# GpSimd's share of the state-times-C products in the scan, and the hand-over from C row to padding mask

A Trainium2 kernel in raw Bass, reviewed for correctness before it was run.

## The reference

~~~python
import numpy as np
import jax
import jax.numpy as jnp
def _softmax(x, axis=-1):
    return jax.nn.softmax(x, axis=axis)
def _gelu(x):
    return jax.nn.gelu(x, approximate=True)
def _silu(x):
    return jax.nn.silu(x)
def _sigmoid(x):
    return jax.nn.sigmoid(x)
def _layernorm(x, axis=-1, eps=1e-05):
    m = jnp.mean(x, axis=axis, keepdims=True)
    v = jnp.var(x, axis=axis, keepdims=True)
    return (x - m) / jnp.sqrt(v + eps)
def _scatter_add(tgt, idx, src, axis=0):
    return tgt.at[idx].add(src)
def _segment_sum(src, seg, n):
    return jax.ops.segment_sum(src, seg, n)
kernel_name = 'mk_decoder_postln_d1_seqx_r8_bbde1d'
def setup_inputs(seed: int=0):
    np.random.seed(seed)
    _w = jnp.asarray
    def _rec_inputs():
        import jax
        import jax.numpy as jnp
        _rk = jax.random.key(seed)
        x = -0.0002928 + 1 * jax.random.normal(jax.random.fold_in(_rk, 1), (32, 128, 128), jnp.float32)
        _lenS = 128 - jax.random.randint(jax.random.fold_in(_rk, 7), (32,), 0, max(1, 128 // 4) + 1, jnp.int32)
        _lenS2 = 128 - jax.random.randint(jax.random.fold_in(_rk, 8), (32,), 0, max(1, 128 // 4) + 1, jnp.int32)
        _ctx_1024P = jax.random.normal(jax.random.fold_in(_rk, 11), (32, 16, 128), jnp.float32)
        _ctx_1024c = jax.random.dirichlet(jax.random.fold_in(_rk, 511), 0.3 * jnp.ones((16,), jnp.float32), (32, 128))
        _ctx_1024t = jnp.einsum('bsk,bkd->bsd', _ctx_1024c, _ctx_1024P)
        _ctx_1024t = _ctx_1024t * jax.lax.rsqrt(jnp.mean(jnp.square(_ctx_1024t)) + 1e-12) * 0.953939
        ctx_1024 = -1.39393e-06 + 0.999914 * (_ctx_1024t + 0.3 * jax.random.normal(jax.random.fold_in(_rk, 611), (32, 128, 128), jnp.float32))
        _validS = jnp.arange(128)[None, :] < _lenS[:, None]
        _validS2 = jnp.arange(128)[None, :] < _lenS2[:, None]
        _causal = jnp.tril(jnp.ones((128, 128), dtype=bool))
        mask_BxS2_if1 = jnp.where(jnp.ones((32, 128), dtype=bool), 1, 0).astype(jnp.int32)
        return (x, ctx_1024, mask_BxS2_if1)
    x, ctx_1024, mask_BxS2_if1 = _rec_inputs()
    def _L0_attn_setup():
        import jax, jax.numpy as jnp
        import numpy as np
        B_, L_, DIM_, DIN_, N_, DTR_, DCONV_ = (2, 256, 128, 256, 16, 64, 4)
        def _ssm_scan(deltaA, deltaB_u):
            def combine(e1, e2):
                a1, b1 = e1
                a2, b2 = e2
                return (a2 * a1, a2 * b1 + b2)
            _, hs = jax.lax.associative_scan(combine, (deltaA, deltaB_u), axis=1)
            return hs
        key = jax.random.key(seed)
        ks = jax.random.split(key, 7)
        s = 0.02
        inp = {'x': jax.random.normal(ks[0], (B_, L_, DIM_), dtype=jnp.float32), 'W_in': jax.random.normal(ks[1], (DIM_, 2 * DIN_), dtype=jnp.float32) * s, 'conv_w': jax.random.normal(ks[2], (DIN_, 1, DCONV_), dtype=jnp.float32) * s, 'conv_b': jnp.zeros((DIN_,), dtype=jnp.float32), 'W_x': jax.random.normal(ks[3], (DIN_, DTR_ + 2 * N_), dtype=jnp.float32) * s, 'W_dt': jax.random.normal(ks[4], (DTR_, DIN_), dtype=jnp.float32) * s, 'b_dt': jnp.zeros((DIN_,), dtype=jnp.float32), 'W_out': jax.random.normal(ks[5], (DIN_, DIM_), dtype=jnp.float32) * s, 'A_log': jnp.log(jnp.broadcast_to(jnp.arange(1, N_ + 1, dtype=jnp.float32), (DIN_, N_))), 'D': jnp.ones((DIN_,), dtype=jnp.float32)}
        return inp
    _L0_attn_all = _L0_attn_setup()
    _L0_attn_in = {k: v for k, v in _L0_attn_all.items() if k in ('W_in', 'conv_w', 'conv_b', 'W_x', 'W_dt', 'b_dt', 'W_out', 'A_log', 'D')}
    del _L0_attn_all
    def _L0_xattn_setup():
        import jax, jax.numpy as jnp
        import numpy as np
        D_MODEL = 128
        N_HEADS = 16
        HEAD_DIM = D_MODEL // N_HEADS
        ROPE_BASE = 10000.0
        def apply_rope(x):
            b, s, h, d = x.shape
            h_half = d // 2
            theta = 1.0 / ROPE_BASE ** (jnp.arange(0, d, 2, dtype=jnp.float32) / d)
            idx_theta = jnp.arange(s, dtype=jnp.float32)[:, None] * theta[None, :]
            cos = jnp.cos(idx_theta)[None, :, None, :]
            sin = jnp.sin(idx_theta)[None, :, None, :]
            xs = x.reshape(b, s, h, h_half, 2)
            x0, x1 = (xs[..., 0], xs[..., 1])
            out = jnp.stack((x0 * cos - x1 * sin, x1 * cos + x0 * sin), axis=-1)
            return out.reshape(b, s, h, d)
        key = jax.random.key(seed)
        ks = jax.random.split(key, 8)
        B, S, D = (2, 256, D_MODEL)
        scale = 0.02
        return {'Q': jax.random.normal(ks[0], (B, S, D), dtype=jnp.float32), 'K': jax.random.normal(ks[1], (B, S, D), dtype=jnp.float32), 'V': jax.random.normal(ks[2], (B, S, D), dtype=jnp.float32), 'attention_mask': jnp.ones((B, S), dtype=jnp.int32), 'Wq': jax.random.normal(ks[3], (D, D), dtype=jnp.float32) * scale, 'Wk': jax.random.normal(ks[4], (D, D), dtype=jnp.float32) * scale, 'Wv': jax.random.normal(ks[5], (D, D), dtype=jnp.float32) * scale, 'Wo': jax.random.normal(ks[6], (D, D), dtype=jnp.float32) * scale, 'bo': jax.random.normal(ks[7], (D,), dtype=jnp.float32) * scale}
    _L0_xattn_all = _L0_xattn_setup()
    _L0_xattn_in = {k: v for k, v in _L0_xattn_all.items() if k in ('Wq', 'Wk', 'Wv', 'Wo', 'bo')}
    del _L0_xattn_all
    def _L0_ffn_setup():
        import jax, jax.numpy as jnp
        import numpy as np
        JITTER_EPS = 0.01
        def phi_routing(logits, jitter_eps=JITTER_EPS):
            m, sel = jax.lax.top_k(logits, 2)
            T, E = logits.shape
            m1 = m[:, :1]
            factor1 = jnp.maximum(jnp.abs(logits), m1)
            mask1 = (m1 - logits) / factor1 > 2.0 * jitter_eps
            p1 = jax.nn.softmax(jnp.where(mask1, -jnp.inf, logits), axis=-1)
            mult1 = jnp.take_along_axis(p1, sel[:, :1], axis=-1)
            m2 = m[:, 1:2]
            factor2 = jnp.maximum(jnp.abs(logits), m2)
            mask2 = (m2 - logits) / factor2 > 2.0 * jitter_eps
            drop_top1 = jnp.arange(E)[None, :] == sel[:, :1]
            p2 = jax.nn.softmax(jnp.where(mask2 | drop_top1, -jnp.inf, logits), axis=-1)
            mult2 = jnp.take_along_axis(p2, sel[:, 1:2], axis=-1)
            return (jnp.concatenate([mult1, mult2], axis=-1), sel)
        key = jax.random.key(seed)
        k = jax.random.split(key, 5)
        B, S, H, F, E = (1, 64, 128, 512, 8)
        return {'hidden_states': jax.random.normal(k[0], (B, S, H), jnp.float32), 'gate_w': jax.random.normal(k[1], (E, H), jnp.float32) * 0.02, 'w1': jax.random.normal(k[2], (E, F, H), jnp.float32) * 0.02, 'w2': jax.random.normal(k[3], (E, H, F), jnp.float32) * 0.02, 'w3': jax.random.normal(k[4], (E, F, H), jnp.float32) * 0.02}
    _L0_ffn_all = _L0_ffn_setup()
    _L0_ffn_in = {k: v for k, v in _L0_ffn_all.items() if k in ('gate_w', 'w1', 'w2', 'w3')}
    del _L0_ffn_all
    return {'x': x, 'ctx_1024': ctx_1024, 'mask_BxS2_if1': mask_BxS2_if1, 'L0_attn_W_in': _L0_attn_in['W_in'], 'L0_attn_conv_w': _L0_attn_in['conv_w'], 'L0_attn_conv_b': _L0_attn_in['conv_b'], 'L0_attn_W_x': _L0_attn_in['W_x'], 'L0_attn_W_dt': _L0_attn_in['W_dt'], 'L0_attn_b_dt': _L0_attn_in['b_dt'], 'L0_attn_W_out': _L0_attn_in['W_out'], 'L0_attn_A_log': _L0_attn_in['A_log'], 'L0_attn_D': _L0_attn_in['D'], 'L0_xattn_Wq': _L0_xattn_in['Wq'], 'L0_xattn_Wk': _L0_xattn_in['Wk'], 'L0_xattn_Wv': _L0_xattn_in['Wv'], 'L0_xattn_Wo': _L0_xattn_in['Wo'], 'L0_xattn_bo': _L0_xattn_in['bo'], 'L0_ffn_gate_w': _L0_ffn_in['gate_w'], 'L0_ffn_w1': _L0_ffn_in['w1'], 'L0_ffn_w2': _L0_ffn_in['w2'], 'L0_ffn_w3': _L0_ffn_in['w3']}
def reference(x, ctx_1024, mask_BxS2_if1, L0_attn_W_in, L0_attn_conv_w, L0_attn_conv_b, L0_attn_W_x, L0_attn_W_dt, L0_attn_b_dt, L0_attn_W_out, L0_attn_A_log, L0_attn_D, L0_xattn_Wq, L0_xattn_Wk, L0_xattn_Wv, L0_xattn_Wo, L0_xattn_bo, L0_ffn_gate_w, L0_ffn_w1, L0_ffn_w2, L0_ffn_w3):
    import jax
    import jax.numpy as jnp
    def _L0_attn_ref(x, W_in, conv_w, conv_b, W_x, W_dt, b_dt, W_out, A_log, D):
        import jax, jax.numpy as jnp
        import numpy as np
        B_, L_, DIM_, DIN_, N_, DTR_, DCONV_ = (2, 256, 128, 256, 16, 64, 4)
        def _ssm_scan(deltaA, deltaB_u):
            def combine(e1, e2):
                a1, b1 = e1
                a2, b2 = e2
                return (a2 * a1, a2 * b1 + b2)
            _, hs = jax.lax.associative_scan(combine, (deltaA, deltaB_u), axis=1)
            return hs
        b, l, dim = x.shape
        d_in, n = A_log.shape
        dt_rank = W_dt.shape[0]
        d_conv = conv_w.shape[-1]
        xr = x @ W_in
        xs, res = (xr[..., :d_in], xr[..., d_in:])
        xc = jax.lax.conv_general_dilated(xs.transpose(0, 2, 1), conv_w, (1,), [(d_conv - 1, 0)], dimension_numbers=('NCH', 'OIH', 'NCH'), feature_group_count=d_in) + conv_b[None, :, None]
        u = jax.nn.silu(xc.transpose(0, 2, 1))
        x_dbl = u @ W_x
        delta = jax.nn.softplus(x_dbl[..., :dt_rank] @ W_dt + b_dt)
        Bm = x_dbl[..., dt_rank:dt_rank + n]
        Cm = x_dbl[..., dt_rank + n:]
        A = -jnp.exp(A_log)
        deltaA = jnp.exp(delta[..., None] * A)
        deltaB_u = delta[..., None] * Bm[:, :, None, :] * u[..., None]
        hs = _ssm_scan(deltaA, deltaB_u)
        y = jnp.einsum('bldn,bln->bld', hs, Cm) + u * D
        y = y * jax.nn.silu(res)
        return y @ W_out
    def _L0_xattn_ref(Q, K, V, attention_mask, Wq, Wk, Wv, Wo, bo):
        import jax, jax.numpy as jnp
        import numpy as np
        D_MODEL = 128
        N_HEADS = 16
        HEAD_DIM = D_MODEL // N_HEADS
        ROPE_BASE = 10000.0
        def apply_rope(x):
            b, s, h, d = x.shape
            h_half = d // 2
            theta = 1.0 / ROPE_BASE ** (jnp.arange(0, d, 2, dtype=jnp.float32) / d)
            idx_theta = jnp.arange(s, dtype=jnp.float32)[:, None] * theta[None, :]
            cos = jnp.cos(idx_theta)[None, :, None, :]
            sin = jnp.sin(idx_theta)[None, :, None, :]
            xs = x.reshape(b, s, h, h_half, 2)
            x0, x1 = (xs[..., 0], xs[..., 1])
            out = jnp.stack((x0 * cos - x1 * sin, x1 * cos + x0 * sin), axis=-1)
            return out.reshape(b, s, h, d)
        b, s, d = Q.shape
        q = (Q @ Wq.T).reshape(b, s, N_HEADS, HEAD_DIM)
        k = (K @ Wk.T).reshape(b, s, N_HEADS, HEAD_DIM)
        v = (V @ Wv.T).reshape(b, s, N_HEADS, HEAD_DIM)
        q = apply_rope(q)
        k = apply_rope(k)
        scores = jnp.einsum('bnhd,bmhd->bhnm', q, k) / jnp.sqrt(jnp.float32(HEAD_DIM))
        pad = (attention_mask != 0)[:, None, None, :]
        scores = jnp.where(pad, scores, -jnp.inf)
        causal = jnp.tril(jnp.ones((s, s), dtype=bool))[None, None]
        scores = jnp.where(causal, scores, -jnp.inf)
        attn = jax.nn.softmax(scores, axis=-1)
        out = jnp.einsum('bhnm,bmhd->bnhd', attn, v).reshape(b, s, d)
        return out @ Wo.T + bo
    def _L0_ffn_ref(hidden_states, gate_w, w1, w2, w3):
        import jax, jax.numpy as jnp
        import numpy as np
        JITTER_EPS = 0.01
        def phi_routing(logits, jitter_eps=JITTER_EPS):
            m, sel = jax.lax.top_k(logits, 2)
            T, E = logits.shape
            m1 = m[:, :1]
            factor1 = jnp.maximum(jnp.abs(logits), m1)
            mask1 = (m1 - logits) / factor1 > 2.0 * jitter_eps
            p1 = jax.nn.softmax(jnp.where(mask1, -jnp.inf, logits), axis=-1)
            mult1 = jnp.take_along_axis(p1, sel[:, :1], axis=-1)
            m2 = m[:, 1:2]
            factor2 = jnp.maximum(jnp.abs(logits), m2)
            mask2 = (m2 - logits) / factor2 > 2.0 * jitter_eps
            drop_top1 = jnp.arange(E)[None, :] == sel[:, :1]
            p2 = jax.nn.softmax(jnp.where(mask2 | drop_top1, -jnp.inf, logits), axis=-1)
            mult2 = jnp.take_along_axis(p2, sel[:, 1:2], axis=-1)
            return (jnp.concatenate([mult1, mult2], axis=-1), sel)
        B, S, H = hidden_states.shape
        E = w1.shape[0]
        x = hidden_states.reshape(-1, H)
        logits = x @ gate_w.T
        routing_weights, selected = phi_routing(logits)
        T = x.shape[0]
        wte = jnp.zeros((T, E), x.dtype).at[jnp.arange(T)[:, None], selected].add(routing_weights)
        out = jnp.zeros_like(x)
        for e in range(E):
            h = jax.nn.silu(x @ w1[e].T) * (x @ w3[e].T)
            out = out + wte[:, e:e + 1] * (h @ w2[e].T)
        return out.reshape(B, S, H)
    x = _layernorm(x + _L0_attn_ref(x, L0_attn_W_in, L0_attn_conv_w, L0_attn_conv_b, L0_attn_W_x, L0_attn_W_dt, L0_attn_b_dt, L0_attn_W_out, L0_attn_A_log, L0_attn_D), axis=-1)
    x = _layernorm(x + _L0_xattn_ref(x, ctx_1024, ctx_1024, mask_BxS2_if1, L0_xattn_Wq, L0_xattn_Wk, L0_xattn_Wv, L0_xattn_Wo, L0_xattn_bo), axis=-1)
    x = _layernorm(x + _L0_ffn_ref(x, L0_ffn_gate_w, L0_ffn_w1, L0_ffn_w2, L0_ffn_w3), axis=-1)
    return x
_drawn_inputs = setup_inputs
def setup_inputs(seed=0):
    import zlib
    import numpy as np
    out = dict(_drawn_inputs(seed))
    spreads = {'L0_attn_conv_b': (0.0, 0.8), 'L0_attn_b_dt': (0.0, 0.8), 'L0_attn_D': (1.0, 0.6)}
    factors = {'L0_attn_W_in': 8.0,
     'L0_attn_conv_w': 8.0,
     'L0_attn_W_x': 8.0,
     'L0_attn_W_dt': 8.0,
     'L0_attn_W_out': 8.0,
     'L0_attn_A_log': 8.0,
     'L0_xattn_Wq': 8.0,
     'L0_xattn_Wk': 8.0,
     'L0_xattn_bo': 2.673,
     'L0_ffn_gate_w': 3.985,
     'L0_ffn_w1': 3.483,
     'L0_ffn_w2': 3.47,
     'L0_ffn_w3': 3.468}
    for name, (base, spread) in spreads.items():
        noise = np.random.default_rng([zlib.crc32(name.encode()), seed]).standard_normal(out[name].shape)
        drawn = base * np.exp(spread * noise) if base else spread * noise
        out[name] = jnp.asarray(drawn.astype(out[name].dtype))
    for name, factor in factors.items():
        out[name] = (out[name] * factor).astype(out[name].dtype)
    return out
~~~

## The kernel before

This version failed with a data race:

~~~text
RaceCondition: Single-core race (core 0)
WRITE(pad) without proper synchronization with prior op WRITE(pad) which is Activation instruction #68, but this WRITE is only synchronized with Activation instructions through #67.
Prior Instruction I-1211 : ACT Activation wait:S[hcp_sb]>=R[Activation_tmp_1208] out=[dt.float32@pad_set:[[512, 128], [1, 512]]] in=[dt.float32@quad_set+512:[[2048, 128], [1, 512]], 0, 1, 0] func=ActivationFunctionType.Copy  update:S[c_sb]++1
Current Instruction I-610 :  PL TensorScalarPtr out=[dt.float32@pad_set:[[512, 128], [1, 512]]] in=[dt.int32@mask_b_set:[[512, 128], [1, 512]], 0, -1000000000000000000000000000000] op0=AluOpType.is_equal reverse0=False op1=AluOpType.mult reverse1=False apply_transpose=False is_tensor_scalar_addr=False is_scalar_tensor_tensor=False is_tensor_tensor_scan=False negate_second_output=False  update:S[pad_sb]++1
~~~

Parts that the change does not touch are left out, as marked.

~~~python
import concourse.bass as bass
from concourse import mybir
from contextlib import ExitStack
F32 = mybir.dt.float32
BF16 = mybir.dt.bfloat16
I32 = mybir.dt.int32
U32 = mybir.dt.uint32
ALU = mybir.AluOpType
ACT = mybir.ActivationFunctionType
AX = mybir.AxisListType
P = 128
B, L, D = 32, 128, 128
S = 4
G = B // S
T = S * L
DIN, NST, DTR, KCONV = 256, 16, 64, 4
H, HD = 16, 8
AHEAD = 3
E, F = 8, 512
FC = F // P
STRIDE = B * L + P
NT = (2 * B * L + E * (P - 1)) // P + 1
NT += -NT % 8
ROW = D + 2
EPS = 1e-5
NEG = -1e30
RESET = 1e25
ROUTER_LINKS, GAPS, CHOSEN = 24, 7, 11
ON_POOL = (1, 5, 9, 13)
NDVE = NST - len(ON_POOL)
def by_dve(n):
    return sum(i not in ON_POOL for i in range(n + 1))
def by_pool(n):
    return sum(i in ON_POOL for i in range(n + 1))
def build(nc, a, out):
    ctx = ExitStack()
    with ctx:
        def sb(name, shape, dt=F32):
            return ctx.enter_context(nc.sbuf_tensor(name, shape, dt))
        def sem(name):
            return ctx.enter_context(nc.semaphore(name))
# ... lines 42 to 159 left out
        t_row = sb("t_row", [P, NT + 8])
        j128 = sb("j128", [P, NT + 8])
        table = sb("table", [P, 2, NT + 8], I32)
        free = qk[:, :, :].rearrange("p i t -> p (i t)")
        xs = free[:, 0:4 * ROW].rearrange("p (b d) -> p b d", b=4)
        xsT = free[:, 4 * ROW:4 * ROW + 2 * P].rearrange("p (b n) -> p b n", b=2)
        sl = zabs
        gg = zpos
        gT = delta[:, :, :].rearrange("p b (c n) -> p b c n", c=FC)
        ys = aoT[:, 0:4 * D].rearrange("p (b d) -> p b d", b=4)
        spare = sb("spare", [P, 8])
        place = sb("place", [P, 8])
        dest = sb("dest", [P, 8], I32)
        yk = [x[:, :, :].rearrange("p k (s d) -> p (k s) d", s=S) for x in (du, u, sres, zabs)]
        acc = (sx, pT[:, 0])
        fstats = pT[:, 1, 0, 0:2 * S * 6].rearrange("p (b s k) -> p b s k", b=2, k=6)
        fmv = pT[:, 1, 1, 0:2 * S * 2].rearrange("p (b s k) -> p b s k", b=2, k=2)
        frstd = pT[:, 1, 2, 0:2 * S].rearrange("p (b s) -> p b s", b=2)
        fin = (x1, x1b)
        bank = [ctx.enter_context(nc.psum_tensor(f"bank{i}", [P, 512], F32)) for i in (0, 1)]
        quad = ctx.enter_context(nc.psum_tensor("quad", [P, 4, 512], F32))
        bank += [quad[:, i] for i in range(4)]
        pair = ctx.enter_context(nc.psum_tensor("pair", [P, 2, 512], F32))
        bank += [pair[:, i] for i in range(2)]
        bank = [b if i > 1 else b[:, :] for i, b in enumerate(bank)]
        y_ps = quad[:, 2:4]
        xg = nc.dram_tensor("xg", (E * STRIDE + P, ROW), F32, kind="Internal").ap()
        y2 = nc.dram_tensor("y2", (2 * B * L + (NT + 1) * P, D), F32, kind="Internal").ap()
        y2r = y2[0:2 * B * L, :].rearrange("(g s t k) d -> g t s (k d)", s=S, t=L, k=2)
        names = """passed w_load w_later w13_load pool_const dve_const act_const
        x_load ctx_load mask_load w2_load xT_ps xT_sb conv_ps res_ps u_sb sres_sb bc_ps dtl_ps bc_hi bc_res1 bc_mid_s bc3_sb dtl_sb
        z_ps zabs_sb zexp_sb softp delta_sb du_sb delta_set
        b_ps b_sb bu_sb a_ps h_sb c_ps c_sb hc_sb hcp_sb y_sum yg_sb o_ps
        ln_sum ln_stat ln_var ln_log ln_rstd x1_sb x1b_sb ln_part x1T_ps x1T_sb cT_ps cT_sb proj_ps v_ps v_sb rot_sb qk_sb k_heads_sb
        pad_sb mask_sb s_ps s_max s_neg p_sb rden_sb pn_sb pT_ps pT_sb pT3_sb pv_ps ao_own_sb aoT_sb wo_ps
        x2_sb x2T_ps x2T_sb lg_ps route gexp_sb rank_ps pos_sb scat x2_sent
        tail tail_store table_sb table_link
        xs_load0 xs_load1 xs_load2 xs_load3 xsT_ps xsT_sb up_ps silu_sb gate_sb gT_ps gT_sb y_ps_s y_sb place_sb dest_sb y_out0 y_out1 y_out2 y_out3
        yk_load0 yk_load1 yk_load2 yk_load3 acc_s f_sum f_stat f_var f_log f_rstd fin_sb fin_rest fin_store0 fin_store1""".split()
        s = {n: sem(n) for n in names}
        xr = a["x"].rearrange("(g s) t d -> g t s d", s=S)
        cr = a["ctx_1024"].rearrange("(g s) t d -> g t s d", s=S)
        mr = a["mask"].rearrange("(g t) -> g t", t=T)
        outr = out.rearrange("(g s) t d -> g t s d", s=S)
        block = ctx.enter_context(nc.Block())
        W_LOADS, W_LATER = [], []
        def load(dst, src):
            W_LOADS.append((dst, src))
        def load_later(dst, src):
            W_LATER.append((dst, src))
        load(w_in[:, :], a["W_in"])
        load(conv_taps, a["conv_w"].partition_broadcast(P))
        load(conv_b[:, :], a["conv_b"])
        load(w_dtl[:, :, :], a["W_x"][:, :, 0:DTR])
        for r in range(3):
            load(w_bc[:, :, r, :], a["W_x"][:, :, DTR:DTR + 2 * NST])
        load(w_dt[:, :], a["W_dt"])
        load(b_dt[:, :], a["b_dt"])
        load_later(w_out[:, :, :], a["W_out"])
        load(a_log[:, :, :], a["A_log"])
        load(d_col[:, :], a["D"])
        for dst, n in ((wqT, "WqT"), (wqrT, "WqrT"), (wkT, "WkT"), (wkrT, "WkrT"), (wvT, "WvT"), (woT, "WoT")):
            load_later(dst[:, :], a[n])
        load_later(bo_b[:, :], a["bo"].partition_broadcast(P))
        load_later(rope[:, :, :], a["rope"])
        load_later(gate_wT[:, :], a["gate_wT"])
        NW, NL = len(W_LOADS), len(W_LATER)
        def early(eng, which):
            for n in which.split():
                eng.sem_inc(s[n], 16 if n in ("fin_store0", "fin_store1") else 1)
        def plain(eng):
            eng.sem_inc(s["passed"], 1)
        @block.sync
        def _(sp):
            early(sp, "fin_store0 fin_store1")
            sp.dma_start(xn[:, :, :], xr[0]).then_inc(s["x_load"], 16)
            for dst, src in W_LOADS[::2]:
                sp.dma_start(dst, src).then_inc(s["w_load"], 16)
            for dst, src in W_LATER:
                sp.dma_start(dst, src).then_inc(s["w_later"], 16)
            def group_in(g, dst, src, count):
                sp.dma_start(dst[:, :, :], src[bass.ds(g, 1)].rearrange("g t s d -> (g t) s d")).then_inc(s[count], 16)
            def mask_in(g):
                sp.dma_start(mask_b[:, :], mr[bass.ds(g, 1)].rearrange("a t -> (a t)").partition_broadcast(P)).then_inc(s["mask_load"], 16)
            group_in(0, cn, cr, "ctx_load")
            mask_in(0)
            for dst, src in ((w1, a["w1T"]), (w3, a["w3T"])):
                sp.dma_start(dst[:, :, :], src).then_inc(s["w13_load"], 16)
            with sp.Fori(0, G - 1) as g:
                sp.wait_ge(s["cT_ps"], g + 1)
                plain(sp)
                group_in(g + 1, cn, cr, "ctx_load")
                sp.wait_ge(s["ln_sum"], 1 + g * 2 + 1)
                plain(sp)
                group_in(g + 1, xn, xr, "x_load")
                sp.wait_ge(s["pad_sb"], 1 + g + 1)
                plain(sp)
                mask_in(g + 1)
            sp.wait_ge(s["pv_ps"], G * 4 * S)
            sp.dma_start(w2, a["w2T"]).then_inc(s["w2_load"], 16)
            sp.wait_ge(s["tail"], 1)
            for e in range(E):
                r = sp.value_load(tail_i[0:1, e:e + 1], min_val=0, max_val=E * STRIDE - P)
                sp.dma_start(xg[bass.ds(r, P), :], zrow[:, :]).then_inc(s["tail_store"], 16)
            sp.dma_start(xg[E * STRIDE:, :], zrow[:, :]).then_inc(s["tail_store"], 16)
            sp.wait_ge(s["table_sb"], 1)
            sp.wait_ge(s["scat"], G * 2 * S * 16)
            sp.wait_ge(s["tail_store"], (E + 1) * 16)
            def rows_in(j, b):
                r = sp.value_load(table[0:1, 1, bass.ds(j, 1)], min_val=0, max_val=E * STRIDE)
                sp.dma_start(xs[:, b, :], xg[bass.ds(r, P), :]).then_inc(s[f"xs_load{b}"], 16)
            for j in range(4):
                rows_in(j, j)
            for j in range(3):
                sp.wait_ge(s["xsT_ps"], 1 + j + 1)
                sp.wait_ge(s["dest_sb"], j + 1)
                rows_in(j + 4, j)
            with sp.Fori(0, NT // 4) as it:
                for b in range(4):
                    j = it * 4 + b
                    sp.wait_ge(s["xsT_ps"], 1 + j + 4)
                    plain(sp)
                    sp.wait_ge(s["dest_sb"], j + 4)
                    plain(sp)
                    rows_in(j + 7, (b + 3) % 4)
            def results_in(g, b):
                sp.dma_start(yk[b].rearrange("p (s k) d -> p s (k d)", k=2), y2r[bass.ds(g, 1)].rearrange("g t s d -> (g t) s d")).then_inc(s[f"yk_load{b}"], 16)
            def store(g, b):
                for n in ("fin_sb", "fin_rest"):
                    sp.wait_ge(s[n], (g + 1) * (S // 2))
                    if not isinstance(g, int):
                        plain(sp)
                sp.dma_start(outr[bass.ds(g, 1)].rearrange("g t s d -> (g t) s d"), fin[b][:, :, :]).then_inc(s[f"fin_store{b}"], 16)
            for b in range(4):
                sp.wait_ge(s[f"y_out{b}"], NT // 4 * 16)
            for b in range(4):
                results_in(b, b)
            with sp.Fori(0, G // 4 - 1) as it:
                for b in range(4):
                    store(4 * it + b, b % 2)
                    results_in(4 * it + b + 4, b)
            for b in range(4):
                store(G - 4 + b, b % 2)
            for b in range(2):
                sp.wait_ge(s[f"fin_store{b}"], 16 + 16 * (G // 2))
        @block.gpsimd
        def _(pool):
            g_ = nc.gpsimd
            early(pool, "pad_sb delta_sb bu_sb x2_sent")
            cs = [0]
            def link(ins):
                cs[0] += 1
                ins.then_inc(s["pool_const"], 1)
                pool.wait_ge(s["pool_const"], cs[0])
            link(g_.memset(ident[:, :], 0.0))
            link(g_.affine_select(out=ident[:, :], in_=ident[:, :], compare_op=ALU.not_equal, fill=1.0, base=0,
                                  pattern=[[-1, P]], channel_multiplier=1))
            link(g_.memset(causal[:, :], 0.0))
            link(g_.affine_select(out=causal[:, :], in_=causal[:, :], compare_op=ALU.is_ge, fill=NEG, base=0,
                                  pattern=[[-1, L]], channel_multiplier=1))
            link(g_.memset(ones_b[:, :], 1.0))
            link(g_.affine_select(out=tri[:, :], in_=ones_b[:, :], compare_op=ALU.is_gt, fill=0.0, base=0,
                                  pattern=[[1, P]], channel_multiplier=-1))
            link(g_.memset(zrow[:, :], 0.0))
            link(g_.iota(zrow[:, D:D + 1], pattern=[[1, 1]], base=2 * B * L, channel_multiplier=1, allow_small_or_imprecise_dtypes=True))
            link(g_.memset(zrow[:, D + 1:D + 2], -1.0))
            link(g_.memset(xT[:, :, :], 0.0))
            link(g_.memset(eps_col[:, :], EPS))
            link(g_.memset(one_col[:, :], 1.0))
            link(g_.memset(ones8[:, :], 1.0))
            link(g_.iota(iota8[:, :], pattern=[[1, E]], base=0, channel_multiplier=0, allow_small_or_imprecise_dtypes=True))
            link(g_.iota(base[:, :], pattern=[[STRIDE, E]], base=0, channel_multiplier=0, allow_small_or_imprecise_dtypes=True))
            link(g_.iota(erow[:, :], pattern=[[STRIDE, E]], base=0, channel_multiplier=0, allow_small_or_imprecise_dtypes=True))
            link(g_.iota(tok2[:, :], pattern=[[2 * L, S]], base=0, channel_multiplier=2, allow_small_or_imprecise_dtypes=True))
            link(g_.iota(k128[:, :], pattern=[[P, B]], base=0, channel_multiplier=0, allow_small_or_imprecise_dtypes=True))
            link(g_.iota(jrow[:, :], pattern=[[1, NT + 8]], base=0, channel_multiplier=0, allow_small_or_imprecise_dtypes=True))
            def times_c(g, n):
                pool.wait_ge(s["h_sb"], 1 + g * 2 * NST + 2 * n + 2)
                pool.wait_ge(s["c_sb"], g * len(ON_POOL) + by_pool(n))
                pool.wait_ge(s["y_sum"], 1 + g * NST + max(0, n - 2))
                g_.tensor_tensor(hc[:, n % 3], hst[:, n % 3], c_row[:, :].unsqueeze(1).broadcast_to((P, 2, T)),
                                 ALU.mult).then_inc(s["hcp_sb"], 1)
            def work(g):
                pool.wait_ge(s["softp"], g + 1)
                pool.wait_ge(s["a_ps"], 1 + g * 2 * NST)
                g_.tensor_tensor(delta[:, :, :], zpos[:, :, :], zabs[:, :, :], ALU.add).then_inc(s["delta_sb"], 1)
                pool.wait_ge(s["delta_sb"], 1 + g + 1)
                g_.tensor_tensor(du[:, :, :], delta[:, :, :], u[:, :, :], ALU.mult).then_inc(s["du_sb"], 1)
                pool.wait_ge(s["du_sb"], g + 1)
                plain(pool)
                for h in range(2):
                    last = g_.memset(delta[:, h, :].rearrange("p (s t) -> p s t", s=S)[:, :, 0:1], RESET)
                    last.then_inc(s["delta_set"], 1)
                for n in range(NST):
                    pool.wait_ge(s["b_sb"], 1 + g * NST + n + 1)
                    pool.wait_ge(s["h_sb"], 1 + g * 2 * NST + max(0, 2 * n - 4))
                    g_.tensor_tensor(bu[:, n % 3], du[:, :, :], b_row[:, n % AHEAD, :].unsqueeze(1).broadcast_to((P, 2, T)),
                                     ALU.mult).then_inc(s["bu_sb"], 1)
                    if n - 3 in ON_POOL:
                        times_c(g, n - 3)
                pool.wait_ge(s["mask_load"], g * 16 + 16)
                plain(pool)
                g_.tensor_scalar(pad[:, :], mask_b[:, :], 0.0, NEG, ALU.is_equal, ALU.mult).then_inc(s["pad_sb"], 1)
                pool.wait_ge(s["pad_sb"], 1 + g + 1)
                pool.wait_ge(s["s_ps"], 1 + g * 8)
                g_.tensor_tensor(mbias[:, :, :], pad[:, :].rearrange("p (s t) -> p s t", s=S),
                                 causal[:, :].unsqueeze(1).broadcast_to((P, S, L)), ALU.add).then_inc(s["mask_sb"], 1)
                for i in (1, 0):
                    pool.wait_ge(s["rot_sb"], g * 4 + 4 - 2 * i)
                    g_.tensor_tensor(qk[:, i, :], rot[:, 2 * i, :], rot[:, 2 * i + 1, :], ALU.add).then_inc(s["qk_sb"], 1)
                pool.wait_ge(s["x1_sb"], g * S + S)
                pool.wait_ge(s["ln_sum"], 1 + g * 2)
                g_.tensor_tensor(x1b[:, :, :], x1[:, :, :], bo_b[:, :].unsqueeze(1).broadcast_to((P, S, D)), ALU.add).then_inc(s["x1b_sb"], 1)
            def scatter(g):
                pool.wait_ge(s["pos_sb"], 1 + g + 1)
                plain(pool)
                for t in range(S):
                    for k in range(2):
                        pool.indirect_dma_start(xg[:, :], bass.IndirectOffsetOnAxis(ap=pos[:, t, k:k + 1], axis=0),
                                                x2[:, t, :], None).then_inc(s["scat"], 16)
                pool.wait_ge(s["scat"], (g + 1) * 2 * S * 16)
                pool.sem_inc(s["x2_sent"], 1)
            pool.wait_ge(s["w_later"], 16 * NL)
            work(0)
            with pool.Fori(1, G) as g:
                work(g)
                scatter(g - 1)
            scatter(G - 1)
            with pool.Fori(0, NT // 8) as it:
                for b in range(8):
                    pool.wait_ge(s["y_sb"], 1 + it * 8 + b + 1)
                    plain(pool)
                    pool.indirect_dma_start(y2[:, :], bass.IndirectOffsetOnAxis(ap=dest[:, b:b + 1], axis=0),
                                            ys[:, b % 4, :], None).then_inc(s[f"y_out{b % 4}"], 16)
            with pool.Fori(0, G // 2) as it:
                for b in range(2):
                    pool.wait_ge(s["f_rstd"], 2 * it + b + 1)
                    plain(pool)
                    pool.wait_ge(s[f"fin_store{b}"], 16 + it * 16)
                    plain(pool)
                    for t in range(S // 2, S):
                        g_.tensor_scalar(fin[b][:, t, :], acc[b][:, t, :], fmv[:, b, t, 0:1], frstd[:, b, t:t + 1],
                                         ALU.subtract, ALU.mult).then_inc(s["fin_rest"], 1)
        @block.scalar
        def _(act):
            A = nc.scalar.activation
            early(act, "a_ps b_sb")
            for dst, src in W_LOADS[1::2]:
                act.dma_start(dst, src).then_inc(s["w_load"], 16)
            act.wait_ge(s["w_load"], 16 * NW)
            act.wait_ge(s["pool_const"], 19)
            A(a_neg[:, :, :], a_log[:, :, :], ACT.Exp).then_inc(s["act_const"], 1)
            act.wait_ge(s["dve_const"], 8)
            def x_in(m):
                act.wait_ge(s["xT_ps"], m + 1)
                A(xT[:, :, KCONV - 1:], bank[7].rearrange("p (s t) -> p s t", s=S), ACT.Copy).then_inc(s["xT_sb"], 1)
            def silus(m):
                nc.scalar.preload_act_table_set("silu_and_others")
                for h in range(2):
                    act.wait_ge(s["conv_ps"], m * 2 + h + 1)
                    A(u[:, h, :], bank[h], ACT.Silu, bias=conv_b[:, h:h + 1]).then_inc(s["u_sb"], 1)
                for h in range(2):
                    act.wait_ge(s["res_ps"], m * 2 + h + 1)
                    A(sres[:, h, :], bank[6 + h], ACT.Silu).then_inc(s["sres_sb"], 1)
                nc.scalar.preload_act_table_set("natural_log_exp_and_others")
            def bc_hi(m):
                act.wait_ge(s["bc_ps"], m + 1)
                A(bc3[:, :], bank[0][0:96, :], ACT.Copy).then_inc(s["bc_hi"], 1)
                act.wait_ge(s["dtl_ps"], m + 1)
                A(dtl[:, :], bank[1][0:DTR, :], ACT.Copy).then_inc(s["dtl_sb"], 1)
            def bc_middle(m):
                act.wait_ge(s["bc_res1"], m + 1)
                A(bc_mid[:, :], bc_rest[:, :], ACT.Copy).then_inc(s["bc_mid_s"], 1)
            def step_parts(m, h):
                act.wait_ge(s["delta_sb"], 1 + m)
                act.wait_ge(s["z_ps"], m * 2 + h + 1)
                A(zabs[:, h, :], bank[1], ACT.Abs, bias=b_dt[:, h:h + 1]).then_inc(s["zabs_sb"], 1)
                A(zpos[:, h, :], bank[1], ACT.Relu, bias=b_dt[:, h:h + 1]).then_inc(s["zabs_sb"], 1)
            def step_exp(m):
                act.wait_ge(s["zabs_sb"], m * 4 + 4)
                A(zabs[:, :, :], zabs[:, :, :], ACT.Exp, scale=-1.0).then_inc(s["zexp_sb"], 1)
            def step_log(m):
                act.wait_ge(s["zexp_sb"], m + 1)
                A(zabs[:, :, :], zabs[:, :, :], ACT.Ln, bias=one_col[:, :]).then_inc(s["softp"], 1)
            def b_out(m, n):
                act.wait_ge(s["b_ps"], m * NST + n + 1)
                act.wait_ge(s["bu_sb"], 1 + m * NST + max(0, n - AHEAD + 1))
                A(b_row[:, n % AHEAD, :], bank[n % 2], ACT.Copy).then_inc(s["b_sb"], 1)
            def decay(m, n):
                for h in range(2):
                    act.wait_ge(s["h_sb"], 1 + m * 2 * NST + max(0, 2 * n + h - 1))
                    A(bank[6 + h], delta[:, h, :], ACT.Exp, scale=a_neg[:, h, n:n + 1]).then_inc(s["a_ps"], 1)
            def scan_start(m):
                for n in range(AHEAD - 1):
                    b_out(m, n)
                act.wait_ge(s["delta_set"], m * 2 + 2)
                decay(m, 0)
            def group(g, last):
                def c_out(n):
                    act.wait_ge(s["c_ps"], g * NST + n + 1)
                    if by_pool(n) > 1:
                        act.wait_ge(s["hcp_sb"], g * len(ON_POOL) + by_pool(n) - 1)
                    A(c_row[:, :], bank[2 + n % 2], ACT.Copy).then_inc(s["c_sb"], 1)
                for n in range(1, NST):
                    if n - 1 in ON_POOL:
                        c_out(n - 1)
                    decay(g, n)
                    if n + AHEAD - 1 < NST:
                        b_out(g, n + AHEAD - 1)
                def ln_scale(k):
                    act.wait_ge(s["ln_var"], g * 2 + k + 1)
                    A(lnv[:, :], mv[:, :, 1], ACT.Ln, bias=eps_col[:, :]).then_inc(s["ln_log"], 1)
                    act.wait_ge(s["ln_log"], g * 2 + k + 1)
                    A(rstd[:, :], lnv[:, :], ACT.Exp, scale=-0.5).then_inc(s["ln_rstd"], 1)
                def exps(t, k):
                    act.wait_ge(s["s_neg"], g * 8 + 2 * t + k + 1)
                    if t >= 2:
                        act.wait_ge(s["pT_ps"], g * 16 + 4 * (t - 2) + 2 * k + 2)
                    for h in range(8 * k, 8 * k + 8):
                        c, j = divmod(h, 4)
                        last = A(prob[:, t % 2, c, j, :], bank[2 + c][:, j * L:(j + 1) * L], ACT.Exp, bias=nmax[:, t % 2, h:h + 1],
                                 accum_out=den[:, t % 2, h:h + 1])
                    last.then_inc(s["p_sb"], 1)
                def pT_out(t, c):
                    act.wait_ge(s["pT_ps"], g * 16 + 4 * t + c + 1)
                    A(pT[:, c % 2], bank[6 + c % 2].rearrange("p (j q) -> p j q", j=4), ACT.Copy).then_inc(s["pT_sb"], 1)
                act.wait_ge(s["cT_ps"], g + 1)
                A(cT[:, :], bank[1], ACT.Copy).then_inc(s["cT_sb"], 1)
                ln_scale(0)
                act.wait_ge(s["x1T_ps"], g + 1)
                A(x1T[:, :], bank[0], ACT.Copy).then_inc(s["x1T_sb"], 1)
                if not last:
                    x_in(g + 1)
                act.wait_ge(s["v_ps"], g + 1)
                A(v[:, :, :], bank[6].rearrange("p (s d) -> p s d", s=S), ACT.Copy).then_inc(s["v_sb"], 1)
                if not last:
                    silus(g + 1)
                exps(0, 0)
                if not last:
                    bc_hi(g + 1)
                exps(0, 1)
                for t in range(S):
                    for k in range(2):
                        pT_out(t, 2 * k)
                        if k == 0:
                            pT_out(t, 1)
                        if t == 0 and not last:
                            step_parts(g + 1, k)
                            if k == 0:
                                bc_middle(g + 1)
                        if t + 1 < S:
                            exps(t + 1, k)
                        if t == 1 and not last:
                            (step_exp, step_log)[k](g + 1)
                ln_scale(1)
                if not last:
                    scan_start(g + 1)
                act.wait_ge(s["x2T_ps"], g + 1)
                A(x2T[:, :], bank[3], ACT.Copy).then_inc(s["x2T_sb"], 1)
                if not last:
                    b_out(g + 1, AHEAD - 1)
                act.wait_ge(s["route"], 1 + g * ROUTER_LINKS + GAPS)
                A(gexp[:, :, :, :], gap[:, :, :, :], ACT.Exp, scale=-1.0).then_inc(s["gexp_sb"], 1)
            x_in(0)
            silus(0)
            bc_hi(0)
            bc_middle(0)
            step_parts(0, 0)
            step_parts(0, 1)
            step_exp(0)
            step_log(0)
            scan_start(0)
            b_out(0, AHEAD - 1)
            with act.Fori(0, G - 1) as g:
                group(g, False)
            group(G - 1, True)
            def x_out(j, b):
                act.wait_ge(s["xsT_ps"], 1 + j + 1)
                A(xsT[:, b, :], bank[7][:, b * P:(b + 1) * P], ACT.Copy).then_inc(s["xsT_sb"], 1)
            def silu(j, b):
                act.wait_ge(s["up_ps"], 1 + 2 * j + 1)
                A(sl[:, b, :], bank[b], ACT.Silu).then_inc(s["silu_sb"], 1)
            nc.scalar.preload_act_table_set("silu_and_others")
            x_out(0, 0)
            x_out(1, 1)
            silu(0, 0)
            act.wait_ge(s["up_ps"], 1 + 2)
            x_out(2, 0)
            silu(1, 1)
            with act.Fori(0, NT // 2) as it:
                for b in range(2):
                    j = it * 2 + b
                    act.wait_ge(s["gT_ps"], j + 1)
                    A(gT[:, b], bank[4 + b].rearrange("p (c n) -> p c n", c=FC), ACT.Copy).then_inc(s["gT_sb"], 1)
                    x_out(j + 3, 1 - b)
                    silu(j + 2, b)
            nc.scalar.preload_act_table_set("natural_log_exp_and_others")
            with act.Fori(0, G // 2) as it:
                for b in range(2):
                    g = 2 * it + b
                    act.wait_ge(s["f_var"], g + 1)
# ... lines 561 to 565 left out
        def _(dve):
            v_ = nc.vector
            TT = v_.tensor_tensor
# ... lines 569 to 606 left out
            def states(m, n):
                if n >= 3 and n - 3 in ON_POOL:
                    dve.wait_ge(s["hcp_sb"], m * len(ON_POOL) + by_pool(n - 3))
                else:
                    dve.wait_ge(s["hc_sb"], 1 + m * NDVE + by_dve(n - 3))
# ... lines 612 to 615 left out
            def group(g, last):
                def times_c(n):
                    dve.wait_ge(s["h_sb"], 1 + g * 2 * NST + 2 * n + 2)
                    dve.wait_ge(s["c_ps"], g * NST + n + 1)
                    dve.wait_ge(s["y_sum"], 1 + g * NST + max(0, n - 2))
                    TT(hc[:, n % 3], hst[:, n % 3], bank[2 + n % 2].unsqueeze(1).broadcast_to((P, 2, T)), ALU.mult).then_inc(s["hc_sb"], 1)
                for n in range(2, NST):
                    if n - 2 not in ON_POOL:
                        times_c(n - 2)
                    states(g, n)
                times_c(NST - 2)
                times_c(NST - 1)
                dve.wait_ge(s["y_sum"], 1 + g * NST + NST)
                dve.wait_ge(s["sres_sb"], g * 2 + 2)
# ... lines 630 to 841 left out
        def _(pe):
            MM = nc.tensor.matmul
            TR = nc.tensor.transpose
# ... lines 845 to 885 left out
            def group(g, final):
                def row_c(n):
                    if n >= 2 and n - 2 in ON_POOL:
                        pe.wait_ge(s["c_sb"], g * len(ON_POOL) + by_pool(n - 2))
                    else:
                        pe.wait_ge(s["hc_sb"], 1 + g * NDVE + by_dve(n - 2))
# ... lines 892 to 895 left out
                for n in range(NST):
                    if n + AHEAD + 1 < NST:
                        row_b(g, n + AHEAD + 1)
                    if n + 2 < NST:
                        row_c(n + 2)
                    if n in ON_POOL:
                        pe.wait_ge(s["hcp_sb"], g * len(ON_POOL) + by_pool(n))
                    else:
                        pe.wait_ge(s["hc_sb"], 1 + g * NDVE + by_dve(n))
# ... lines 905 to 1073 left out
def kernel(**inputs):
# ... lines 1075 to 1085 left out
    cos = np.repeat(np.tile(np.cos(ang).T, (H, 1)), 2, axis=0)
    sin = np.repeat(np.tile(np.sin(ang).T, (H, 1)), 2, axis=0)
# ... lines 1088 to 1102 left out
    aps = {k: nc.dram_tensor(f"in_{k}", v.shape, mb.dt.from_np(v.dtype), kind="ExternalInput").ap() for k, v in arrays.items()}
    o = nc.dram_tensor("out_0", (B, L, D), mb.dt.float32, kind="ExternalOutput").ap()
# ... lines 1105 to 1108 left out
~~~

## The change

The scan's multiplications by C are split between VectorE and GpSimd, with GpSimd taking the states in `ON_POOL = (1, 5, 9, 13)`. GpSimd runs each of its products three steps behind the `bu` products, so the loop over `n` reaches states 1, 5 and 9. The change runs the product for state 13 after the loop. GpSimd then consumes all four C rows that ScalarE copies out, and does so before it builds the padding mask in the same memory.

~~~diff
--- before.py
+++ after.py
@@ -356,8 +356,9 @@
                     g_.tensor_tensor(bu[:, n % 3], du[:, :, :], b_row[:, n % AHEAD, :].unsqueeze(1).broadcast_to((P, 2, T)),
                                      ALU.mult).then_inc(s["bu_sb"], 1)
                     if n - 3 in ON_POOL:
                         times_c(g, n - 3)
+                times_c(g, ON_POOL[-1])
                 pool.wait_ge(s["mask_load"], g * 16 + 16)
                 plain(pool)
                 g_.tensor_scalar(pad[:, :], mask_b[:, :], 0.0, NEG, ALU.is_equal, ALU.mult).then_inc(s["pad_sb"], 1)
                 pool.wait_ge(s["pad_sb"], 1 + g + 1)
~~~

## The check

The check is the build for the chip, then a run in the instruction-level simulator with its race detector on. The run must end, and the outputs must be finite and agree with the reference within bounds. The ways it can end:

A. it passes
B. a data race: two accesses to the same memory (SBUF, PSUM or DRAM) that nothing orders, a PSUM bank conflict among them
C. a semaphore race: a wait that different increments can meet, or an increment or clear that is not ordered with a wait and can change what the wait sees
D. deadlock or hang: instructions wait on each other for ever, whether the build finds the cycle, the simulator stops, or the run times out
E. NaN or inf turns up in an output or on the way
F. wrong values: finite, but they differ from the reference by more than the check allows
G. a read of memory that was never written or still holds another tile's data, or an access out of bounds
H. the build refuses the kernel: no space, an operand or instruction that the hardware rules do not allow, or a check of the builder such as low-precision accumulation
I. the chip stops the program with an error

## The review, before the run

**What the old report says.** `pad` and `c_row` share storage: the ScalarE Copy from `quad_set+512` (bank 3) writes `pad_set`. In the old loop `n - 3` stops at 12, so state 13 was never multiplied and GpSimd never waited for the fourth C row.

The added call waits for `c_sb >= g*4 + by_pool(13)`, which is g*4+4. The reported ScalarE write is therefore ordered before the `pad` write.

**Counts.** `hcp_sb` and `c_sb` now both rise by 4 per group.
- TensorE's wait at n=13 is `hcp_sb >= g*4+4`, and it can now be met.
- ScalarE's `c_out(13)` needs `hcp_sb >= g*4+3`, which `times_c(9)` supplies.
- `hc_sb` keeps 12 per group, matching `NDVE`.

**`hc` slot.** State 13 uses slot 1, last used by state 10. The wait `y_sum >= 1+16g+11` covers states 0 to 10. Safe.

**`hst` slot.** State 13 reads slot 1 after `h_sb >= 1+32g+28`. The next writer is state 1 of the next group. VectorE first waits for `y_sum >= 1+16g+16`, and TensorE reaches that only after `hcp_sb` is g*4+4. Safe, provided the elided call for that state follows the `y_sum` wait.

**Bank 3.** `row_c(15)` waits for `c_sb` at g*4+4, so it cannot overwrite the bank while `c_out(13)` reads it. Safe.

**Deadlock.**
- `times_c(13)` follows `bu` 15, whose `b_out(15)` depends on `row_b(15)`, issued at TensorE's n=11.
- `c_out(13)` needs `row_c(13)`, also issued at n=11.
- TensorE blocks on `hcp_sb` at n=13, after both.
- VectorE's states 14 and 15 wait on products 11 and 12, not 13.
- No cycle appears.

**Next group's `c_out(1)` writing `c_row`.** It has no `hcp_sb` wait. It should be ordered through `mask_sb`, VectorE's score step, `s_neg` and `exps`. The VectorE part is elided.

**Least trusted place: the `pad` write right after the new call.** `times_c(g, 13)` reads `c_row`. The next data instruction on GpSimd is `g_.tensor_scalar(pad[:, :], mask_b[:, :], ...)`, which overwrites the same bytes.

Between the two stand only the `mask_load` wait and `plain(pool)`. The mask DMA does not depend on `hcp_sb`, and the increment of `passed` signals no completion of the product. So no semaphore path leads from the end of product 13 to the `pad` write. Program order alone holds them apart.

Products 1, 5 and 9 do not have this gap. A later `bu` wait on `h_sb` passes through VectorE's `states`, which waited for `hcp_sb`. For product 9 the path is `states(12)`, then `bu` 15 with `h_sb >= 1+32g+26`.

Elsewhere the kernel waits explicitly for a same-engine overwrite after a read. GpSimd waits for `du_sb`, with a `plain`, before the memset of `delta` that the `du` product reads. VectorE waits on its own `hc_sb` before rewriting `hst`. That suggests the detector does not accept program order alone.

The Trainium skill's GPSIMD Engine Reference says completion of one Pool instruction does not hold back the next. Each core keeps its own 16 partitions, so real data damage here is unlikely, but the detector may still report the pair. A wait for `hcp_sb >= g*4+4` before the `pad` write would close it.

**Numerics, shapes, space.** The call uses the same operands and broadcast as the earlier products, allocates nothing and changes no dtype. No new uninitialised read is visible.

Chances: A 0.38, B 0.51, C 0.01, D 0.04, E 0.01, F 0.03, G 0.01, H 0.01, I 0.00.

Forecast: B

## The result

The version failed with a data race.

~~~text
RaceCondition: Single-core race (core 0)
WRITE(pad) without proper synchronization with prior op READ(pad) which is Pool instruction #48, but this WRITE is only synchronized with Pool instructions through #45.
Prior Instruction I-611 :  PL TensorTensor wait:S[y_sum]>=12 out=[dt.float32@hc_set+1024:[[3072, 128], [1, 1024]]] in=[dt.float32@scan_set+4096:[[6144, 128], [1, 1024]], dt.float32@pad_set:[[512, 128], [0, 2], [1, 512]]] op=AluOpType.mult  update:S[hcp_sb]++1
Current Instruction I-614 :  PL TensorScalarPtr out=[dt.float32@pad_set:[[512, 128], [1, 512]]] in=[dt.int32@mask_b_set:[[512, 128], [1, 512]], 0, -1000000000000000000000000000000] op0=AluOpType.is_equal reverse0=False op1=AluOpType.mult reverse1=False apply_transpose=False is_tensor_scalar_addr=False is_scalar_tensor_tensor=False is_tensor_tensor_scan=False negate_second_output=False  update:S[pad_sb]++1
~~~

## The repair

A later version passed the same check. Against the failing version:

~~~diff
--- before.py
+++ after.py
@@ -352,18 +352,20 @@
                     last.then_inc(s["delta_set"], 1)
                 for n in range(NST):
                     pool.wait_ge(s["b_sb"], 1 + g * NST + n + 1)
                     pool.wait_ge(s["h_sb"], 1 + g * 2 * NST + max(0, 2 * n - 4))
                     g_.tensor_tensor(bu[:, n % 3], du[:, :, :], b_row[:, n % AHEAD, :].unsqueeze(1).broadcast_to((P, 2, T)),
                                      ALU.mult).then_inc(s["bu_sb"], 1)
                     if n - 3 in ON_POOL:
                         times_c(g, n - 3)
                 times_c(g, ON_POOL[-1])
+                pool.wait_ge(s["hcp_sb"], (g + 1) * len(ON_POOL))
+                plain(pool)
                 pool.wait_ge(s["mask_load"], g * 16 + 16)
                 plain(pool)
                 g_.tensor_scalar(pad[:, :], mask_b[:, :], 0.0, NEG, ALU.is_equal, ALU.mult).then_inc(s["pad_sb"], 1)
                 pool.wait_ge(s["pad_sb"], 1 + g + 1)
                 pool.wait_ge(s["s_ps"], 1 + g * 8)
                 g_.tensor_tensor(mbias[:, :, :], pad[:, :].rearrange("p (s t) -> p s t", s=S),
                                  causal[:, :].unsqueeze(1).broadcast_to((P, S, L)), ALU.add).then_inc(s["mask_sb"], 1)
                 for i in (1, 0):
                     pool.wait_ge(s["rot_sb"], g * 4 + 4 - 2 * i)
~~~

## Why

**The fault.** The added `times_c(g, ON_POOL[-1])` reads `c_row`, and the next data instruction on GpSimd overwrites the same bytes:

`g_.tensor_scalar(pad[:, :], mask_b[:, :], 0.0, NEG, ALU.is_equal, ALU.mult).then_inc(s["pad_sb"], 1)`

The declaration that lays `c_row` over `pad` is left out. The report shows it: the second input of the TensorTensor is `pad_set:[[512, 128], [0, 2], [1, 512]]`, which is the `c_row` operand broadcast over two halves.

Between the two instructions stand `pool.wait_ge(s["mask_load"], g * 16 + 16)` and `plain(pool)`. The first waits for a DMA that does not depend on the product. The second increments `passed`, which says nothing about the product having ended. The product itself increments `hcp_sb`, and GpSimd waits for `hcp_sb` nowhere before the `pad` write.

**The message in numbers.** The prior instruction carries `wait:S[y_sum]>=12`. For n = 13 and g = 0 the code gives 1 + 0 + max(0, 11) = 12, so this is the product of state 13 in group 0. Its output `hc_set+1024` is slot 13 % 3 = 1.

The order of GpSimd's instructions, with #48 taken from the report:
- 19 constants come before group 0.
- The `delta` add, the `du` product and two memsets follow.
- The loop has 16 `bu` products and the C products of states 1, 5 and 9, which end at #47.
- The added product is #48, the number in the report.

On this count #45 is `bu` 13. That is where knowledge ends. `times_c` for 13 waits for `h_sb >= 1 + 28`, so state 13 is finished on VectorE, and with it `bu` 13. No wait covers `bu` 14, `bu` 15 or the product #48. Only #48 touches `pad`, so it is the one reported.

**Why it was not there before.** The old loop reached `n - 3` = 12 at most, so the last reader of `c_row` was the product of state 9 (#44). `bu` 15 waits for `h_sb >= 27`, which needs VectorE's state 12, which waits for `hcp_sb` at 3. That read was ordered. The change orders ScalarE's last C copy, the subject of the first report, through the `c_sb` wait, and adds a new, unordered reader.

**The repair.** The line that removes the fault is `pool.wait_ge(s["hcp_sb"], (g + 1) * len(ON_POOL))`. In group 0 it waits for 4. In the printed code only GpSimd's C products increment `hcp_sb`, four per group, so the value is reached only when the product of state 13 has completed. The `pad` write comes after the wait in GpSimd's order. This is a real ordering of read before write, not a way to hide the pair from the detector.

The added `plain(pool)` increments `passed` and does not itself signal the product. Whether the repair needs it is not settled: the same function has consecutive waits without one (`softp`, then `a_ps`), and no run without it is shown (not run). The repaired version passed, so neither the reported pairs nor the wait itself causes a failure.

## On a chip

Probably only the checker objects. The Trainium skill's GPSIMD Engine Reference says a core starts the next Pool instruction when it has finished its share of the previous one, and places the danger where another core's partitions are read; here, by the report's access patterns, each core would read and then overwrite `pad` on its own 16 partitions. This is reasoning from that page, and a chip run is not shown (not run).

## The review in hindsight

The review named the fault and the letter. The deciding step was "So no semaphore path leads from the end of product 13 to the `pad` write", reached by asking of each wait after the new call whether it depends on `hcp_sb`. It then checked the older products and found that 1, 5 and 9 are covered through VectorE's `states`, which left only the new one.

Its proposed wait for `hcp_sb >= g*4+4` is the wait of the repair, since `(g + 1) * len(ON_POOL)` is the same number.

One weak point is the narrow lead of B over A, 0.51 against 0.38. It rested on doubt whether the detector accepts program order within one engine. VectorE's wait on its own `hc_sb` before rewriting `hst`, which the review cited, was already good evidence that it does not; the wait for `du_sb` before the `delta` memset is weaker evidence, because the `bu` products that read `du` come after it too.

## What to carry to other kernels

When a call is added that reads a buffer sharing memory with another, look at the next writer of those bytes, also on the same engine, and name the semaphore that shows the read has ended. In this detector, instruction order on one engine did not order a read before a later write; a wait on the reader's own increment did. Earlier calls of the same helper may be safe only because a later wait passes through another engine, and the last call may have no such wait before the next writer.
